# A change to a kernel

A Trainium2 kernel in raw Bass. Each change is traced through the code before it is run; then its result is given, and at the end why.

## The inputs

From the reference program:

~~~python
kernel_name = 'mk_adaln_d1_jaxref_r2_3463e7'
_drawn_inputs = setup_inputs
def setup_inputs(seed: int=0):
    np.random.seed(seed)
    _w = jnp.asarray
    def _L0_attn_setup():
        import jax, jax.numpy as jnp
        import numpy as np
        D_MODEL = 512
        N_HEAD = 16
        SEG = 128
        HEAD_DIM = D_MODEL // N_HEAD
        SCALE = 1.0 / HEAD_DIM ** 0.5
        key = jax.random.key(seed)
        ks = jax.random.split(key, 9)
        B, L, D = (4, 2048, D_MODEL)
        s = 1.0 / np.sqrt(D)
        x = jax.random.normal(ks[0], (B, L, D), dtype=jnp.float32)
        Wq = jax.random.uniform(ks[1], (D, D), jnp.float32, -s, s)
        bq = jax.random.uniform(ks[2], (D,), jnp.float32, -s, s)
        Wk = jax.random.uniform(ks[3], (D, D), jnp.float32, -s, s)
        bk = jax.random.uniform(ks[4], (D,), jnp.float32, -s, s)
        Wv = jax.random.uniform(ks[5], (D, D), jnp.float32, -s, s)
        bv = jax.random.uniform(ks[6], (D,), jnp.float32, -s, s)
        Wo = jax.random.uniform(ks[7], (D, D), jnp.float32, -s, s)
        bo = jax.random.uniform(ks[8], (D,), jnp.float32, -s, s)
        return {'x': x, 'Wq': Wq, 'bq': bq, 'Wk': Wk, 'bk': bk, 'Wv': Wv, 'bv': bv, 'Wo': Wo, 'bo': bo}
    _L0_attn_in = _L0_attn_setup()
    def _L0_ffn_setup():
        import jax, jax.numpy as jnp
        import numpy as np
        B, S, D, H, E = (8, 1024, 512, 2048, 16)
        key = jax.random.key(seed)
        ks = jax.random.split(key, 4)
        sd = 1.0 / np.sqrt(D).astype(np.float32)
        sh = 1.0 / np.sqrt(H).astype(np.float32)
        return {'x': jax.random.normal(ks[0], (B, S, D), jnp.float32), 'Wg': jax.random.normal(ks[1], (D, E), jnp.float32) * sd, 'bg': jnp.zeros((E,), jnp.float32), 'W1': jax.random.normal(ks[2], (E, D, H), jnp.float32) * sd, 'b1': jnp.zeros((E, H), jnp.float32), 'W2': jax.random.normal(ks[3], (E, H, D), jnp.float32) * sh, 'b2': jnp.zeros((E, D), jnp.float32)}
    _L0_ffn_in = _L0_ffn_setup()
    _L0_c = _w((lambda *s: np.random.randn(*s).astype(np.float32) * 0.05)(4, 512))
    _L0_wmod = _w((lambda *s: np.random.randn(*s).astype(np.float32) * 0.05)(512, 6 * 512) * 512 ** (-0.5))
    _d = {'L0_attn_x': _L0_attn_in['x'], 'L0_attn_Wq': _L0_attn_in['Wq'], 'L0_attn_bq': _L0_attn_in['bq'], 'L0_attn_Wk': _L0_attn_in['Wk'], 'L0_attn_bk': _L0_attn_in['bk'], 'L0_attn_Wv': _L0_attn_in['Wv'], 'L0_attn_bv': _L0_attn_in['bv'], 'L0_attn_Wo': _L0_attn_in['Wo'], 'L0_attn_bo': _L0_attn_in['bo'], 'L0_ffn_Wg': _L0_ffn_in['Wg'], 'L0_ffn_bg': _L0_ffn_in['bg'], 'L0_ffn_W1': _L0_ffn_in['W1'], 'L0_ffn_b1': _L0_ffn_in['b1'], 'L0_ffn_W2': _L0_ffn_in['W2'], 'L0_ffn_b2': _L0_ffn_in['b2'], 'L0_c': _L0_c, 'L0_wmod': _L0_wmod}
    _x0 = _d['L0_attn_x']
    _d['L0_attn_x'] = jax.random.normal(jax.random.fold_in(jax.random.key(seed), 1), (4, 2048, 512), dtype=_x0.dtype)
    del _x0
    return _d
def setup_inputs(seed=0):
    import zlib
    import numpy as np
    out = dict(_drawn_inputs(seed))
    spreads = {'L0_ffn_bg': (0.0, 0.466), 'L0_ffn_b1': (0.0, 0.8), 'L0_ffn_b2': (0.0, 0.8)}
    factors = {'L0_attn_bq': 25.503, 'L0_attn_bk': 64.0, 'L0_attn_bv': 6.748, 'L0_attn_bo': 7.74}
    for name, (base, spread) in spreads.items():
        noise = np.random.default_rng([zlib.crc32(name.encode()), seed]).standard_normal(out[name].shape)
        drawn = base * np.exp(spread * noise) if base else spread * noise
        out[name] = jnp.asarray(drawn.astype(out[name].dtype))
    for name, factor in factors.items():
        out[name] = (out[name] * factor).astype(out[name].dtype)
    return out
~~~

## The kernel

This version passes the check below. Parts that the changes do not touch are left out, as marked.

~~~python
from contextlib import ExitStack
import concourse.bass as bass
from concourse import mybir
F32 = mybir.dt.float32
F32R = mybir.dt.float32r
BF16 = mybir.dt.bfloat16
I32 = mybir.dt.int32
ACT = mybir.ActivationFunctionType
ALU = mybir.AluOpType
AX_X = mybir.AxisListType.X
P = 128
GS = 4
ROWS = GS * P
HEAD_DIM = 32
SCALE = HEAD_DIM ** -0.5
EPS = 1e-5
# ... lines 17 to 23 stand in the diff
        self.half, self.par, self.n = half, par, half * 2 + par
    def plus(self, k):
        q = self.par + k
        return Group(self.half + q // 2, q % 2)
def build_block(nc, x, wq, bq, wk, bk, wv, bv, wo, bo, wg, bg, w1, b1, w2, b2, cond, wmod, out):
    NBATCH, L, D = x.shape
    T = NBATCH * L
    KC = D // P
    NG = T // ROWS
    GPB = L // ROWS
    NSEG = T // P
    E = wg.shape[1]
# ... lines 36 to 40 left out
    assert D == 512 and ROWS == 512 and CAP == ROWS and KC == 4 and HC == 4 and NSEG == 64 and NB % 2 == 0
    x_rows = x.rearrange("b l d -> (b l) d")
    out_rows = out.rearrange("b l d -> (b l) d")
    mod_dram = nc.dram_tensor("mod_rows", (NBATCH, 7, D), F32, kind="Internal").ap()
    qc_dram = nc.dram_tensor("query_consts", (NBATCH, 1), F32, kind="Internal").ap()
    global_dram = nc.dram_tensor("global_rows", (NSEG, D), F32, kind="Internal").ap()
    h2_dram = nc.dram_tensor("h2_rows", (T, D), F32, kind="Internal").ap()
# ... lines 48 to 52 left out
    cursor = [base]
# ... lines 54 to 59 left out
    def keep(name, shape, dt):
        t, end = at(name, shape, dt, cursor[0])
        cursor[0] = end + (-end) % 32
        return t
    def region(kilobytes):
        start = cursor[0]
        cursor[0] += kilobytes * KB
        assert cursor[0] <= limit
        return start
    def over(start, *tensors):
        made = []
        for name, shape, dt in tensors:
            t, start = at(name, shape, dt, start)
            made.append(t)
        return made
    ident = keep("ident", [P, P], F32)
    tri = keep("tri", [P, P], BF16)
    ones = keep("ones", [P, P], BF16)
    seg_batch = keep("seg_batch", [NBATCH, NSEG], F32)
    QUAD = P // KC
    wg_s = keep("wg_s", [P, KC, QUAD], F32)
# ... lines 81 to 87 stand in the diff
    qc_bc = keep("qc_bc", [P, NBATCH], F32)
    half_neg = keep("half_neg", [P, GS], F32)
    count = keep("count", [P, E], BF16)
    over_tile = keep("over_tile", [P, GS, GS - 1], F32)
# ... lines 92 to 98 stand in the diff
     VE2, MN2, RS2, NR2, QC, QCS, QRAW) = (per_tok[:, i, :] for i in range(24))
    stats = [keep(f"stats{i}", [P, GS, 6], F32) for i in range(2)]
    mv = [keep(f"mv{i}", [P, GS, 2], F32) for i in range(2)]
    slot_i = [keep(f"slot_i{i}", [P, GS], I32) for i in range(2)]
    pay = [keep(f"pay{i}", [P, GS, 2], I32) for i in range(2)]
    sc_t = keep("sc_t", [P, KC, NBATCH], F32)
    bk_cols = keep("bk_cols", [P, KC, NBATCH], F32)
    sb_col, cb_col = sc_t, bk_cols
    q_const = keep("q_const", [P, 4], F32)
    q_const_g = keep("q_const_g", [NSEG, 1], F32)
    bv_pad = keep("bv_pad", [P, KC, QUAD], F32)
    quad_sum = keep("quad_sum", [P, NSEG], F32)
    tok_h = keep("tok_h", [P, GS], I32)
    tok_x = [keep(f"tok_x{i}", [P, GS], I32) for i in range(2)]
    tok_g = keep("tok_g", [P, GS], I32)
    gate_x = keep("gate_x", [P, GS], F32)
# ... lines 115 to 121 left out
    full = [P, KC, D]
# ... lines 123 to 129 left out
    u_hi, u_lo = over(r_u, ("u_hi", full, F32R), ("u_lo", full, F32R))
    h2 = over(r_h2, ("h2_0", full, F32), ("h2_1", full, F32))
# ... lines 132 to 138 stand in the diff
    wv_s, wo_s = over(r_u, ("wv_s", full, F32), ("wo_s", full, F32))
    *m_f, g_u = over(cursor[0], *((f"m_f{c}", [P, D], F32) for c in range(KC - 1)), ("g_u", [NSEG, D], F32))
# ... lines 141 to 151 left out
    modr, sc_rows = over(r_h2, ("modr", [NBATCH, 7, D], F32), ("sc_rows", [NBATCH, D], F32))
    g_x, g_a, g_b = over(r_p, ("g_x", [NSEG, D], F32), ("g_a", [NSEG, D], F32), ("g_b", [NSEG, D], F32))
    b1_rows, bo_row, bqk, hg_t = over(r_tab, ("b1_rows", [P, 2, P], F32), ("bo_row", [1, D], F32),
                                      ("bqk", [NBATCH, 2, D], F32), ("hg_t", [P, KC, NSEG], F32))
    g_ga, brow, u_row, gg_t = over(r_tab + 8 * KB, ("g_ga", [NSEG, D], F32), ("brow", [P, D], F32),
                                      ("u_row", [1, D], F32), ("gg_t", [P, KC, NSEG], F32))
    sg, pg, pg_t, table_init, sc_tmp, bias_rows, g_c, m_f3 = over(
        r_tab + 16 * KB, ("sg", [NSEG, NSEG], F32), ("pg", [NSEG, P], F32),
        ("pg_t", [NSEG, NSEG], F32), ("table_init", [P, E * CAP // P, 2], I32),
        ("sc_tmp", [NBATCH, D], F32), ("bias_rows", [3 * KC, P], F32),
        ("g_c", [NSEG, D], F32), ("m_f3", [P, D], F32))
# ... lines 163 to 185 left out
    big, (t1_last, pt_bank, lg_bank, pos_bank) = banks[:4], banks[4:]
    s_bank = big[3]
    y_bank, h_bank = banks[:4], banks[4:]
    def sem(name):
        return stack.enter_context(nc.semaphore(name))
    made = sem("made")
    ident_made = sem("ident_made")
    init_made = sem("init_made")
# ... lines 194 to 197 left out
    wg_in, bg_in, bo_in, bqk_in, b1_in = (sem(f"{k}_in") for k in ("wg", "bg", "bo", "bqk", "b1"))
# ... lines 199 to 219 left out
    pt_full, pt_hi_done, pt_split, av_full, av_taken = (sem(k) for k in (
        "pt_full", "pt_hi_done", "pt_split", "av_full", "av_taken"))
    x2_ready, ln2_step, ln2_ready, ln2_rstd, xn2_done, h2_ready = (sem(k) for k in (
        "x2_ready", "ln2_step", "ln2_ready", "ln2_rstd", "xn2_done", "h2_ready"))
# ... lines 224 to 232 stand in the diff
    table_in, index_step, tok_h_ready, tok_x_ready, gate_ready, gb_in = (sem(k) for k in (
        "table_in", "index_step", "tok_h_ready", "tok_x_ready", "gate_ready", "gb_in"))
# ... lines 235 to 248 left out
    sp_passed, pe_passed, act_passed, dve_passed, pool_passed = (sem(f"{k}_passed") for k in (
        "sp", "pe", "act", "dve", "pool"))
    def wait_past(eng, s, n):
        if not isinstance(n, int) or n > 0:
            eng.wait_ge(s, n)
    def stand_alone(eng, passed):
        eng.sem_inc(passed, 1)
    def chunk(k):
        return slice(k * P, (k + 1) * P)
    def batch_of(g):
        return g.n // GPB
    def group_rows(rows, g):
        return rows[bass.ds(g.n * ROWS, ROWS), :].rearrange("(s p) d -> p s d", p=P)
# ... lines 262 to 271 left out
    def quadrant(q, j, rows):
        return pro_bank(q)[j * QUAD:j * QUAD + rows, :]
    Z3, Z2, Z1, Z = (Group(NG // 2 - 2 + q // 2, q % 2) for q in range(4))
    POOL_MADE = 9
    KEY_STEP = 1 << 14
    FIRST_TAB = 16
# ... lines 278 to 283 stand in the diff
        elif b == 1:
            wait_past(eng, y_full, GS * e)
# ... lines 286 to 289 left out
    def _(sp):
# ... lines 291 to 296 left out
        for k in range(KC):
            sp.dma_start(wk_s[:, k, :], wk[chunk(k), :]).then_inc(wqk_in[k], 16)
            sp.dma_start(wq_s[:, k, :], wq[chunk(k), :]).then_inc(wqk_in[k], 16)
# ... lines 300 to 304 left out
        def load_wmod(m):
            sp.dma_start(wm_s[m][:], wmod[:, m * D:(m + 1) * D].rearrange("(c p) n -> p c n", p=P)) \
# ... lines 307 to 309 left out
        load_x(Group(0, 0))
        for i, b in enumerate((bq, bk)):
# ... lines 312 to 318 stand in the diff
        sp.dma_start(wg_s[:, :, 0:E], wg.rearrange("(c p) e -> p c e", p=P)).then_inc(wg_in, 16)
        sp.wait_ge(init_made, 2)
# ... lines 321 to 328 left out
        def spread(row, n):
            return mod_dram[:, row, :].unsqueeze(0).to_broadcast([n, NBATCH, D])
        for b in range(NBATCH):
            seg = slice(b * (NSEG // NBATCH), (b + 1) * (NSEG // NBATCH))
            sp.dma_start(g_b[seg, :], mod_dram[b:b + 1, VC, :].to_broadcast([NSEG // NBATCH, D])).then_inc(vcg_in, 16)
            sp.dma_start(q_const_g[seg, :], qc_dram[b:b + 1, :].to_broadcast([NSEG // NBATCH, 1])).then_inc(vcg_in, 16)
        sp.dma_start(vc_tab[:], spread(VC, P)).then_inc(tab_in, 16)
        sp.dma_start(qc_bc[:], qc_dram.rearrange("b a -> a b").to_broadcast([P, NBATCH])).then_inc(tab_in, 16)
# ... lines 337 to 399 left out
        sp.wait_ge(scattered[Z2.par], 16 * GS * Z2.half)
# ... lines 401 to 404 left out
        for par in range(2):
            sp.wait_ge(scattered[par], 16 * GS * (NG // 2))
        sp.dma_start(table[:], slots).then_inc(table_in, 16)
        sp.dma_start(b2_bc[:], b2[0:1, :].to_broadcast([P, D])).then_inc(b2_in, 16)
        def expert(e, first, last):
            for b in range(NB):
# ... lines 411 to 417 left out
                if b == 1 and not first:
                    sp.wait_ge(y_taken, 4 * e)
                    stand_alone(sp, sp_passed)
                    sp.dma_start(b2_bc[:], b2[bass.ds(e, 1), :].to_broadcast([P, D])).then_inc(b2_in, 16)
# ... lines 422 to 425 left out
        for par in range(2):
# ... lines 427 to 430 left out
    def _(pe):
# ... lines 432 to 561 left out
        for i, row in enumerate((SB, CB)):
            for k in range(KC):
                at_col = (i * KC + k) * NBATCH
                last = pe.transpose(pro_bank(SCOL)[:, at_col:at_col + NBATCH], modr[:, row, chunk(k)],
                                    ident[0:NBATCH, 0:NBATCH])
        product(SCOL, last)
        def summary_probs():
            pe.wait_ge(gsum_prob, 1)
            bank_free(PGT)
            product(PGT, pe.transpose(pro_bank(PGT)[:, 0:NSEG], pg[:], ident[0:NSEG, 0:NSEG]))
# ... lines 572 to 575 left out
        def summary_rows():
            pe.wait_ge(brow_ready, 1)
            pe.wait_ge(pro_evac, PGT + 1)
            bank_free(TG)
            pe.matmul(pro_bank(TG)[0:NSEG, :], pg_t[:], g_u[:], start=True, stop=False)
# ... lines 581 to 589 stand in the diff
                      count[:].unsqueeze(1).to_broadcast([P, GS, E]), start=False, stop=False)
            for s in range(GS - 1):
                last = pe.matmul(pos_bank[:, (s + 1) * E:GS * E].rearrange("p (s e) -> p s e", e=E), ones[:],
# ... lines 593 to 602 stand in the diff
            last.then_inc(pt_full, 1)
        def attend(g, s):
            split3(pe, big[s][:, :], pt_hi[:, s, :], pt_lo[:, s, :], u_hi[:, s, :], u_lo[:, s, :], True, True) \
                .then_inc(av_full, 1)
        def values(s):
            for k in range(KC):
# ... lines 609 to 620 stand in the diff
                for k in range(KC):
                    last = pe.matmul(bank[:, chunk(s)], gt[:, k, chunk(s)], ht[g.par][:, k, chunk(s)],
                                     start=(k == 0), stop=(k == KC - 1))
            last.then_inc(s_full, 1)
# ... lines 625 to 649 stand in the diff
            for s in range(GS):
                pe.wait_ge(u_split, 4 * Z.n + s + 1)
                attend(Z, s)
            pe.wait_ge(h2_ready, 4 * Z1.n + 4)
            for k in range(KC):
                pe.wait_ge(x2_ready, 4 * Z.n + k + 1)
                for s in range(GS):
                    last = pe.transpose(big[k][:, chunk(s)], h2[Z1.par][:, s, chunk(k)], ident[:])
                last.then_inc(h2t_full, 1)
            quarters(Z1)
            def first_slots(which):
# ... lines 661 to 664 left out
                                         start=(which == 0 and s == 0 and part == 0),
                                         stop=(which == 2 and s == GS - 1 and part == 1))
# ... lines 667 to 675 stand in the diff
                    if s == GS - 1:
# ... lines 677 to 685 stand in the diff
            first_slots(2)
        def iteration(i, cur, prev, prev2, nxt, prev3, last_turn=False):
            n = i.n
            p1, p2 = i.plus(-1), i.plus(-2)
# ... lines 690 to 702 stand in the diff
                pe.wait_ge(h2_ready, 4 * p2.n + 4)
                for k in range(KC):
# ... lines 705 to 708 left out
                    for s in range(GS):
                        last = pe.transpose(big[(k + 2) % 4][:, chunk(s)], h2[p2.par][:, s, chunk(k)], ident[:])
                    last.then_inc(h2t_full, 1)
            if prev3:
                ranks(i.plus(-3))
            if g_tiles:
                if prev2:
                    pe.wait_ge(h2t_done, 4 * p2.n + 1)
# ... lines 717 to 720 left out
            if g_tiles:
                if prev2:
                    pe.wait_ge(h2t_done, 4 * p2.n + 2)
                elif prev:
                    pe.wait_ge(exp_done, 4 * p1.n + 4)
                g_tile(i, 3)
            if prev:
                pe.wait_ge(u_split, 4 * p1.n + 4)
                pe.wait_ge(pt_split, p1.n + 1)
                if prev2:
                    pe.wait_ge(h2t_done, 4 * p2.n + 4)
# ... lines 732 to 895 left out
        pe.wait_ge(route, RT * NG)
# ... lines 897 to 904 left out
    def _(act):
        def copy_out(q, dst, src, scale=1.0):
            act.wait_ge(pro_full, q + 1)
            act.activation(dst, src, ACT.Copy, scale=scale).then_inc(pro_evac, 1)
        for k in range(KC):
            act.wait_ge(wqk_in[k], 32)
            act.activation(wk_hi[:, k, :], wk_s[:, k, :], ACT.Copy).then_inc(pro_hi_done, 1)
            act.activation(wq_hi[:, k, :], wq_s[:, k, :], ACT.Copy).then_inc(pro_hi_done, 1)
# ... lines 913 to 915 left out
        for k in range(KC):
            act.activation(wv_hi[:, k, :], wv_s[:, k, :], ACT.Copy).then_inc(pro_hi_done, 1)
# ... lines 918 to 922 left out
        act.wait_ge(init_made, DVE_MADE)
        act.activation(bv_pad[:, :, 0], pro_bank(BCOL)[:, 2 * KC:3 * KC], ACT.Copy)
        act.activation(bk_cols[:], pro_bank(BCOL)[:, KC:2 * KC].unsqueeze(2).to_broadcast([P, KC, NBATCH]),
                       ACT.Copy).then_inc(pro_evac, 1)
# ... lines 927 to 948 left out
        def empty_u(g, s):
            act.wait_ge(u_full, 4 * g.n + s + 1)
            act.activation(u_hi[:, s, :], big[s][:, :], ACT.Copy).then_inc(u_hi_done, 1)
# ... lines 952 to 979 left out
        act.activation(cb_col[:].rearrange("p k b -> p (k b)"), pro_bank(SCOL)[:, KC * NBATCH:2 * KC * NBATCH], ACT.Copy)
# ... lines 981 to 986 left out
        def exps(g, bank):
            act.wait_ge(negb_ready, g.n + 1)
            for s in range(GS):
# ... lines 990 to 1000 stand in the diff
        def normalise2(g, s):
            act.activation(h2[g.par][:, s, :], xr[g.par][:, s, :], ACT.Identity, bias=NR2[:, s:s + 1],
                           scale=RS2[:, s:s + 1]).then_inc(xn2_done, 1)
        def empty_scaled(s):
# ... lines 1005 to 1010 stand in the diff
        def last_turns():
# ... lines 1012 to 1018 stand in the diff
                               ident[:].unsqueeze(1).to_broadcast([P, KC, P]), ACT.Copy, scale=0.0) \
                    .then_inc(xh_cleared, 1)
            exps(Z, t1_last)
            router_exp(Z2)
            act.wait_ge(ln2_rstd, 2 * Z1.n + 2)
            normalise2(Z1, 0)
            normalise2(Z1, 1)
            empty_scaled(0)
            empty_scaled(1)
            normalise2(Z1, 2)
            probs_high(Z)
            empty_scaled(2)
            normalise2(Z1, 3)
# ... lines 1032 to 1034 left out
            columns1(2)
            columns1(3)
# ... lines 1037 to 1053 stand in the diff
            p1, p2 = i.plus(-1), i.plus(-2)
            g_tiles = cur and not (isinstance(n, int) and n == 0)
            if prev:
                exps(p1, s_bank)
            if prev3:
                router_exp(i.plus(-3))
            if g_tiles:
# ... lines 1061 to 1066 stand in the diff
                                   bias=sb_col[:, k, bass.ds(batch_of(p2), 1)]).then_inc(h2t_done, 1)
            if g_tiles:
# ... lines 1069 to 1084 left out
            empty_u(i, 3)
            if nxt:
# ... lines 1087 to 1094 stand in the diff
        iteration(Group(1, 1), True, True, True, True, True)
        with act.Fori(2, NG // 2 - 1) as half:
            for par in range(2):
                iteration(Group(half, par), True, True, True, True, True)
        iteration(Z1, True, True, True, True, True)
        iteration(Z, True, True, True, False, True, True)
        last_turns()
        def w2_high(n, e, b):
            act.wait_ge(w2_in[b % 2], 16 * (NB // 2 * e + b // 2 + 1))
            results_done(act, e, b)
            act.activation(w2_hi[b % 2][:], raw[2 * (b % 2) + 1][:], ACT.Copy).then_inc(w2_hi_done, 1)
        def w1_high(n, e, b):
            act.wait_ge(w1_in[b % 2], 16 * (NB // 2 * e + b // 2 + 1))
            wait_past(act, h1_full, 4 * n - 4)
            act.activation(w1_hi[b % 2][:], raw[2 * (b % 2)][:], ACT.Copy).then_inc(w1_hi_done, 1)
        def relu(e, b, j):
# ... lines 1111 to 1115 left out
            stand_alone(act, act_passed)
# ... lines 1117 to 1119 left out
        def rows_high(e):
            for k in range(KC):
                act.wait_ge(bt_full, 4 * e + k + 1)
                act.activation(bt_hi[:, k, :], h_bank[k][:, :], ACT.Copy).then_inc(bt_hi_done, 1)
        for k in range(KC):
            act.wait_ge(half_full, k + 1)
            act.activation(bt_hi[:, k, 2 * P:4 * P], y_bank[k][:, 2 * P:4 * P], ACT.Copy).then_inc(half_hi, 1)
        for k in range(KC):
            act.wait_ge(bt_full, k + 1)
            act.activation(bt_hi[:, k, 0:2 * P], y_bank[k][:, 0:2 * P], ACT.Copy).then_inc(bt_hi_done, 1)
        def expert(e, first, last):
            for b in range(NB):
# ... lines 1132 to 1136 left out
                elif not last:
# ... lines 1138 to 1151 left out
    def _(dve):
        dve.memset(wg_s[:], 0.0).then_inc(wg_cleared, 1)
        dve.memset(table_init[:, :, 0:1], NO_TOKEN).then_inc(init_made, 1)
        dve.memset(table_init[:, :, 1:2], 0).then_inc(init_made, 1)
        dve.memset(count[:], 0.0).then_inc(init_made, 1)
        dve.memset(pg[:], 0.0).then_inc(init_made, 1)
        dve.memset(half_neg[:], -0.5).then_inc(init_made, 1)
        dve.memset(bv_pad[:], 0.0).then_inc(init_made, 1)
        dve.memset(quad_sum[:], 0.0).then_inc(init_made, 1)
# ... lines 1161 to 1166 stand in the diff
                .then_inc(split_made, 1)
            dve.wait_ge(pro_hi_done, 2 * k + 2)
            dve.tensor_tensor(wq_lo[:, k, :], wq_s[:, k, :], wq_hi[:, k, :].bitcast(F32), ALU.subtract) \
                .then_inc(split_made, 1)
        dve.wait_ge(sc_step, 1)
        dve.tensor_scalar(sc_tmp[:], sc_tmp[:], 1.0, None, ALU.add).then_inc(sc_step, 1)
# ... lines 1173 to 1176 left out
        def half_stats(g, lo):
# ... lines 1178 to 1185 left out
            dve.tensor_scalar(VE2[:, both], mv[1][:, both, 1], EPS, None, ALU.add).then_inc(ln2_ready, 1)
            dve.tensor_scalar(MN2[:, both], mv[1][:, both, 0], -1.0, None, ALU.mult).then_inc(ln2_ready, 1)
        def layer_stats(g, rows, step, ready, per_step, st, mvt, ve, mn, used, parts=P, segs=GS):
            used()
            for s in range(segs):
                dve.bn_stats(st[0:parts, s, :], rows[:, s, :]).then_inc(step, 1)
            dve.wait_ge(step, per_step * g + segs)
            stand_alone(dve, dve_passed)
            for s in range(segs):
                dve.bn_aggr(mvt[0:parts, s, :], st[0:parts, s, :]).then_inc(step, 1)
            dve.wait_ge(step, per_step * g + 2 * segs)
            dve.tensor_scalar(ve[0:parts, 0:segs], mvt[0:parts, 0:segs, 1], EPS, None, ALU.add).then_inc(ready, 1)
            dve.tensor_scalar(mn[0:parts, 0:segs], mvt[0:parts, 0:segs, 0], -1.0, None, ALU.mult).then_inc(ready, 1)
# ... lines 1199 to 1202 left out
        def split_weights(q, src, hi, lo, cast):
            for c in range(KC):
# ... lines 1205 to 1207 left out
                dve.tensor_tensor(lo[:, c, :], src[c], hi[:, c, :].bitcast(F32), ALU.subtract).then_inc(split_made, 1)
# ... lines 1209 to 1263 left out
        dve.tensor_tensor(hg, hg, each_summary(0), ALU.add).then_inc(hg_step, 1)
# ... lines 1265 to 1274 left out
        link(dve.tensor_scalar(modr[:, CB, :], modr[:, CB, :], 1.0, None, ALU.add))
# ... lines 1276 to 1283 left out
        dve.reduce_max(MX[0:NSEG, 0:1], sg[:], AX_X).then_inc(gsum_step, 1)
        dve.wait_ge(gsum_step, 5)
        dve.scalar_tensor_tensor(out=MXC[0:NSEG, 0:1], in0=MX[0:NSEG, 0:1], scalar=SCALE, in1=q_const[0:NSEG, 3:4],
                                 op0=ALU.mult, op1=ALU.add).then_inc(gsum_step, 1)
        dve.wait_ge(gsum_step, 6)
        dve.tensor_tensor(NEGB[0:NSEG, 0:1], q_const[0:NSEG, 3:4], MXC[0:NSEG, 0:1], ALU.subtract).then_inc(gsum_negb, 1)
# ... lines 1290 to 1294 left out
        dve.wait_ge(bo_in, 16)
        dve.tensor_tensor(brow[0:1, :], brow[0:1, :], bo_row[:], ALU.add).then_inc(brow_ready, 1)
# ... lines 1297 to 1322 stand in the diff
            f = 5 * which
# ... lines 1324 to 1330 stand in the diff
                .then_inc(first_step, 1)
            dve.wait_ge(first_step, f + 1)
            dve.scalar_tensor_tensor(out=key, in0=V_MIN, scalar=float(KEY_STEP), in1=part, op0=ALU.mult, op1=ALU.add) \
# ... lines 1334 to 1337 left out
            dve.tensor_tensor(first_pick[:, which, :, 1, :], first_tile[:], segment.unsqueeze(2).to_broadcast([P, GS, GS]),
                              ALU.mult).then_inc(first_step, 1)
            dve.wait_ge(first_step, f + 3)
            dve.tensor_tensor(first_sel[:, which, :, :], slot_no[:].unsqueeze(1).to_broadcast([P, GS, P]),
                              key.unsqueeze(2).to_broadcast([P, GS, P]), ALU.is_equal).then_inc(first_ready, 1)
        def first_index():
            dve.wait_ge(first_full, 1)
            dve.wait_ge(first_step, FIRST_TAB)
            dve.tensor_tensor(tok_h[:], t1_last[:, 0:GS], first_f[:, 0, :], ALU.add).then_inc(tok_h_ready, 1)
# ... lines 1347 to 1388 stand in the diff
            dve.wait_ge(s_full, g.n + 1)
            dve.reduce_max(MX, bank[:, :].rearrange("p (s t) -> p s t", t=P), AX_X).then_inc(mx_step, 1)
            dve.wait_ge(mx_step, 2 * g.n + 1)
            dve.wait_ge(qc_ready, g.n + 1)
            dve.scalar_tensor_tensor(out=MXC, in0=MX, scalar=SCALE, in1=QCS2[g.par], op0=ALU.mult, op1=ALU.add) \
                .then_inc(mx_step, 1)
            dve.wait_ge(mx_step, 2 * g.n + 2)
            dve.tensor_tensor(NEGB, QCS2[g.par], MXC, ALU.subtract).then_inc(negb_ready, 1)
        def probabilities(g):
# ... lines 1398 to 1400 left out
            dve.tensor_tensor(prob[:], prob[:], PREC.unsqueeze(2).to_broadcast([P, GS, P]), ALU.mult) \
                .then_inc(prob_ready, 1)
        def probs_low(g):
            dve.wait_ge(pt_hi_done, g.n + 1)
            dve.tensor_tensor(pt_lo[:].rearrange("p s t -> p (s t)"), pt_bank[:, :],
                              pt_hi[:].rearrange("p s t -> p (s t)").bitcast(F32), ALU.subtract).then_inc(pt_split, 1)
# ... lines 1407 to 1421 left out
        def last_residual(s):
            dve.wait_ge(av_full, 4 * Z.n + s + 1)
            dve.tensor_tensor(xr[Z.par][:, s, :], xr[Z.par][:, s, :], big[s][:, :], ALU.add).then_inc(x2_ready, 1)
# ... lines 1425 to 1428 left out
        def last_turns():
# ... lines 1430 to 1450 left out
            dve.wait_ge(x2_stored[Z1.par], 16 * (Z1.half + 1))
# ... lines 1452 to 1457 left out
        def iteration(i, cur, prev, prev2, nxt, prev3, last_turn=False):
            n = i.n
            p1, p2, p3 = i.plus(-1), i.plus(-2), i.plus(-3)
# ... lines 1461 to 1531 left out
        def result_rows(e):
            for i in range(GS):
# ... lines 1534 to 1538 left out
                dve.tensor_tensor(yo[:, j, :], y_bank[j][:, :], b2_bc[:], ALU.add).then_inc(y_taken, 1)
# ... lines 1540 to 1547 left out
        def add_results(e):
            dve.wait_ge(xo_in, 16 * GS * (e + 1))
            for i in range(GS):
                q, j = 4 * e + i, GS - 1 - i
                dve.wait_ge(y_scaled, q + 1)
                dve.tensor_tensor(yo[:, j, :], yo[:, j, :], xo[:, j, :], ALU.add).then_inc(y_ready, 1)
        def last_rows(e):
# ... lines 1555 to 1562 left out
            for j in range(GS):
                dve.wait_ge(bias_step, j + 1)
                dve.tensor_tensor(xo[:, j, :], xo[:, j, :], yo[:, j, :], ALU.add).then_inc(bias_step, 1)
            for i in range(GS):
# ... lines 1567 to 1572 left out
                dve.tensor_tensor(yo[:, j, :], yo[:, j, :], xo[:, j, :], ALU.add).then_inc(y_ready, 1)
# ... lines 1574 to 1577 left out
        def first_low_piece(j, done):
            dve.tensor_tensor(w1_lo[0][:, :, chunk(j)], raw[0][:, :, chunk(j)], w1_hi[0][:, :, chunk(j)].bitcast(F32),
                              ALU.subtract).then_inc(done, 1)
# ... lines 1581 to 1594 left out
        def expert_tables():
# ... lines 1596 to 1599 left out
            for b in range(2, NBATCH + 1):
                dve.wait_ge(index_step, b)
                dve.scalar_tensor_tensor(out=batch_f[:, b - 1, :], in0=tok_f[:], scalar=float(L * b),
                                         in1=batch_f[:, b - 2, :], op0=ALU.is_ge, op1=ALU.add).then_inc(index_step, 1)
# ... lines 1604 to 1652 left out
    def _(pool):
        pool.memset(ident[:], 0.0).then_inc(ident_made, 1)
# ... lines 1655 to 1675 left out
        pool.wait_ge(init_made, DVE_MADE)
        def inverse_root(g, ready, step, ve, mn, rs, nr, parts=P, segs=GS):
# ... lines 1678 to 1681 left out
            pool.tensor_tensor(nr[0:parts, 0:segs], mn[0:parts, 0:segs], rs[0:parts, 0:segs], ALU.mult).then_inc(step, 1)
        def normalise1(g):
# ... lines 1684 to 1686 left out
            for s in range(GS):
                pool.tensor_scalar(xa[g.par][:, s, :], xa[g.par][:, s, :], RS1[:, s:s + 1], NR1[:, s:s + 1], ALU.mult,
                                   ALU.add).then_inc(xn_done, 1)
# ... lines 1690 to 1701 left out
        def scatter(g):
            pool.wait_ge(route, RT * g.n + RT)
# ... lines 1704 to 1718 left out
        def store_h2(g):
# ... lines 1720 to 1722 left out
            pool.dma_start(group_rows(h2_dram, g), h2[g.par][:], accum_op=ALU.add).then_inc(h2_stored[g.par], 16)
        def last_turns():
# ... lines 1725 to 1740 left out
            for lo in (0, 2):
                pool.wait_ge(h2_ready, 4 * Z.n + lo + 2)
                pool.dma_start(group_rows(h2_dram, Z)[:, lo:lo + 2, :], xr[Z1.par][:, lo:lo + 2, :],
                               accum_op=ALU.add).then_inc(h2_stored[Z.par], 16)
            pool.wait_ge(first_in, 16)
            scatter(Z2)
            pool.wait_ge(h2_stored[Z1.par], 16 * (Z1.half + 1))
# ... lines 1748 to 1752 left out
        def add_global(g):
# ... lines 1754 to 1756 left out
            pool.dma_start(xr[g.par][:], part, accum_op=ALU.add).then_inc(xr_summed[g.par], 16)
# ... lines 1758 to 1801 left out
        for par in range(2):
# ... lines 1803 to 1834 left out
~~~

## The check

Each version is built for the chip and then run in the instruction-level simulator with its race detector on. The run must end, and the outputs must be finite and agree with the reference within bounds. A version can fail by a data race, a semaphore race, a deadlock, NaN or inf, wrong values, a read of memory that it has not written, or a refusal by the build. The simulator fills memory that was never written with NaN and refuses most reads of bytes that still belong to an earlier tile. The race detector takes semaphore waits and drains, with what follows from them, as order. Queue order serves between TensorE's matmuls and transposes, except in the row-tile case below; on another engine it does not order a compute instruction's write after an earlier compute instruction's read, whatever the distance. It also counts as data races, when nothing orders them, two engines on one PSUM bank and 32-partition quadrant, reads included; two matmuls from different row tiles of one tiling mode into one bank and quadrant; and two Pool instructions in which different Q7 cores both read or both write the same 16 partitions, the cores being counted from each operand's start partition. A wait on an engine's compute instruction covers its earlier compute instructions. Most reads of SBUF or PSUM bytes last written under another tensor's name are refused, padding included.

## Change 1, to the kernel above

~~~diff
--- before.py
+++ after.py
@@ -17,7 +17,7 @@
 GATE_FLOOR = 0.25
 NO_SLOT = 1 << 20
 FAR_BELOW = -3.0e38
-RT = 20
+RT = 19
 SA, CA, GA, SB, CB, GB, VC = range(7)
 class Group:
     def __init__(self, half, par):
@@ -81,7 +81,8 @@
     b1_col = keep("b1_col", [P, E * H // P], F32)
     tokids = keep("tokids", [P, NSEG], I32)
     eidx = keep("eidx", [P, GS, E], F32)
-    bg_bc = keep("bg_bc", [P, E], F32)
+    bg_row = keep("bg_row", [1, GS, E], F32)
+    one_row = keep("one_row", [1, P], F32)
     mod_col = keep("mod_col", [P, 2, KC, NBATCH], F32)
     u_col = keep("u_col", [P, KC], F32)
     bias_col = keep("bias_col", [P, 3 * KC], F32)
@@ -92,7 +93,7 @@
     tile_ends = keep("tile_ends", [P, GS, GS - 1], F32)
     expert_rows = keep("expert_rows", [1, E + 1], I32)
     onehot = keep("onehot", [P, GS, E], BF16)
-    lg, lg_d, lg_v, lg_e, lg_r = (keep(f"lg{i}", [P, GS, E], F32) for i in range(5))
+    lg_d, lg_v, lg_e, lg_r = (keep(f"lg{i}", [P, GS, E], F32) for i in range(4))
     osum = keep("osum", [P, E], F32)
     per_tok = keep("per_tok", [P, 24, GS], F32)
     (LG_MX, V_MIN, RANK, OVER, SLOT_A, SLOT_B, TILE, LG_SUM, MX, MXC, NEGB, PSUMS, PREC, VE1, MN1, RS1, NR1,
@@ -132,7 +133,7 @@
     h2t, = over(r_h2t, ("h2t", full, F32))
     seg_sq = [P, GS, P]
     prob, pt_hi, pt_lo = over(r_p, ("prob", seg_sq, F32), ("pt_hi", seg_sq, F32R), ("pt_lo", seg_sq, F32R))
-    logit_parts, qc_junk = over(cursor[0], ("logit_parts", [P, ROWS], F32), ("qc_junk", [P, D], F32))
+    qc_junk, = over(cursor[0], ("qc_junk", [P, D], F32))
     batch_rows = [P, NBATCH, D]
     ga_tab, cb_tab, sb_tab, vc_tab = over(r_tab, *((f"{k}_tab", batch_rows, F32) for k in ("ga", "cb", "sb", "vc")))
     wq_s, wk_s = over(r_xr, ("wq_s", full, F32), ("wk_s", full, F32))
@@ -224,9 +225,7 @@
     x2_stored = [sem(f"x2_stored{i}") for i in range(2)]
     shift_stored = [sem(f"shift_stored{i}") for i in range(2)]
     h2_stored = [sem(f"h2_stored{i}") for i in range(2)]
-    h2t_full, h2t_done, parts_full, parts_out, lg_full = (sem(k) for k in (
-        "h2t_full", "h2t_done", "parts_full", "parts_out", "lg_full"))
-    lg_step = sem("lg_step")
+    h2t_full, h2t_done, lg_full = (sem(k) for k in ("h2t_full", "h2t_done", "lg_full"))
     route, route_exp, pos_full = (sem(k) for k in ("route", "route_exp", "pos_full"))
     scattered = [sem(f"scattered{i}") for i in range(2)]
     count_full, rows_counted = sem("count_full"), sem("rows_counted")
@@ -278,6 +277,8 @@
     NO_TOKEN = T
     SPLIT_WV, SPLIT_M, SPLIT_WO, SPLIT_V = 2 * KC, 3 * KC, 4 * KC, 5 * KC
     DVE_MADE = 7
+    DVE_ROW = DVE_MADE + KC + 1
+    logits = lg_bank[:, 0:GS * E]
     def results_done(eng, e, b):
         if b == 0:
             wait_past(eng, g2_done, (NB - 1) * e)
@@ -312,7 +313,8 @@
             sp.dma_start(bqk[:, i, :], b.rearrange("(a d) -> a d", a=1).to_broadcast([NBATCH, D])).then_inc(bqk_in, 16)
         sp.dma_start(g_x[:], x_rows.rearrange("(n p) d -> n p d", p=P)[:, 0, :]).then_inc(summ_in, 16)
         sp.dma_start(bo_row[:], bo.rearrange("(a d) -> a d", a=1)).then_inc(bo_in, 16)
-        sp.dma_start(bg_bc[:], bg.rearrange("(a d) -> a d", a=1).to_broadcast([P, E])).then_inc(bg_in, 16)
+        sp.dma_start(bg_row[:], bg.rearrange("(a b e) -> a b e", a=1, b=1).to_broadcast([1, GS, E])) \
+            .then_inc(bg_in, 16)
         sp.dma_start(b1_rows[:], b1.rearrange("e (c p) -> (e c) p", p=P).rearrange("(t r) p -> r t p", r=P)) \
             .then_inc(b1_in, 16)
         sp.wait_ge(wg_cleared, 1)
@@ -581,9 +583,11 @@
             product(TG, pe.matmul(pro_bank(TG)[0:NSEG, :], quad_sum[:], brow[:], start=False, stop=True))
         pe.wait_ge(split_made, SPLIT_V + KC)
         pe.wait_ge(wg_in, 16)
+        pe.wait_ge(bg_in, 16)
+        pe.wait_ge(init_made, DVE_ROW)
         pe.wait_ge(made, POOL_MADE)
         def ranks(g):
-            pe.wait_ge(route, RT * g.n + 6)
+            pe.wait_ge(route, RT * g.n + 5)
             flat = onehot[:].rearrange("p s e -> p (s e)")
             pe.matmul(pos_bank[:, 0:GS * E], tri[:], flat, start=True, stop=False)
             pe.matmul(pos_bank[:, 0:GS * E].rearrange("p (s e) -> p s e", e=E), ones[:],
@@ -593,10 +597,6 @@
                                  onehot[:, s:s + 1, :].to_broadcast([P, GS - 1 - s, E]),
                                  start=False, stop=(s == GS - 2))
             last.then_inc(pos_full, 1)
-        def turn_parts():
-            for s in range(GS):
-                last = pe.transpose(pt_bank[:, chunk(s)], logit_parts[:, chunk(s)], ident[:])
-            last.then_inc(lg_full, 1)
         def turn_probs():
             for s in range(GS):
                 last = pe.transpose(pt_bank[:, chunk(s)], prob[:, s, :], ident[:])
@@ -609,12 +609,18 @@
                 last = split3(pe, big[s][:, :], ht_hi[:, k, chunk(s)], ht_lo[:, k, chunk(s)], v_hi[:, k, :],
                               v_lo[:, k, :], k == 0, k == KC - 1)
             last.then_inc(u_full, 1)
+        def quarters(g):
+            wait_past(pe, route, RT * (g.n - 1) + 2)
+            pe.matmul(logits, one_row[:], bg_row[:].rearrange("a s e -> a (s e)"), start=True, stop=False)
+            for k in range(KC):
+                pe.wait_ge(h2t_done, 4 * g.n + k + 1)
+                for s in range(GS):
+                    last = pe.matmul(logits[:, s * E:(s + 1) * E], h2t[:, k, chunk(s)], wg_s[:, k, 0:E],
+                                     start=False, stop=(k == KC - 1 and s == GS - 1))
+            last.then_inc(lg_full, 1)
         def router(g):
             pe.wait_ge(h2t_done, 4 * g.n + 4)
-            for k in range(KC):
-                last = pe.matmul(lg_bank[k * QUAD:(k + 1) * QUAD, :], wg_s[:, k, :], h2t[:, k, :],
-                                 start=True, stop=True)
-            last.then_inc(parts_full, 1)
+            quarters(g)
         def scores(g, bank):
             pe.wait_ge(gt_done, 4 * g.n + 4)
             for s in range(GS):
@@ -625,25 +631,15 @@
         def keep_busy(times, bank):
             for _ in range(times):
                 pe.matmul(bank[:, :], ident[:], ga_tab[:, 0, :], start=True, stop=True)
-        def quarters(g):
-            for k in range(KC):
-                pe.wait_ge(h2t_done, 4 * g.n + k + 1)
-                last = pe.matmul(lg_bank[k * QUAD:(k + 1) * QUAD, :], wg_s[:, k, :], h2t[:, k, :],
-                                 start=True, stop=True)
-            last.then_inc(parts_full, 1)
         def last_turns():
             scores(Z, t1_last)
             router(Z2)
             for s in range(GS):
                 pe.wait_ge(av_taken, 4 * Z1.n + s + 1)
                 values(s)
-                if s == 0:
-                    pe.wait_ge(parts_out, Z2.n + 1)
-                    turn_parts()
-                elif s == 1:
+                if s == 1:
                     ranks(Z2)
                 elif s == 2:
-                    pe.wait_ge(lg_step, Z2.n + 1)
                     pe.wait_ge(prob_ready, Z.n + 1)
                     turn_probs()
             pe.wait_ge(pt_split, Z.n + 1)
@@ -667,9 +663,6 @@
                 if which == 2:
                     last.then_inc(first_full, 1)
             for s in range(GS):
-                if s == 2:
-                    pe.wait_ge(parts_out, Z1.n + 1)
-                    turn_parts()
                 pe.wait_ge(xn2_done, 4 * Z.n + s + 1)
                 for k in range(KC):
                     last = pe.transpose(big[k][:, chunk(s)], h2[Z.par][:, s, chunk(k)], ident[:])
@@ -677,9 +670,6 @@
                         last.then_inc(h2t_full, 1)
             quarters(Z)
             ranks(Z1)
-            pe.wait_ge(parts_out, Z.n + 1)
-            pe.wait_ge(lg_step, Z1.n + 1)
-            turn_parts()
             first_slots(0)
             first_slots(1)
             ranks(Z)
@@ -690,13 +680,6 @@
             g_tiles = cur and not (isinstance(n, int) and n == 0)
             if g_tiles:
                 g_tile(i, 0)
-            if prev3:
-                pe.wait_ge(parts_out, i.plus(-3).n + 1)
-                if prev2:
-                    pe.wait_ge(pt_split, p2.n + 1)
-                stand_alone(pe, pe_passed)
-                wait_past(pe, lg_step, i.plus(-3).n)
-                turn_parts()
             if g_tiles:
                 g_tile(i, 1)
             if prev2:
@@ -990,11 +973,8 @@
                 act.activation(prob[:, s, :], bank[:, chunk(s)], ACT.Exp, bias=NEGB[:, s:s + 1], scale=SCALE,
                                accum_out=PSUMS[:, s:s + 1]).then_inc(exp_done, 1)
         def router_exp(g):
-            act.wait_ge(route, RT * g.n + 3)
+            act.wait_ge(route, RT * g.n + 2)
             act.activation(lg_e[:], lg_d[:], ACT.Exp).then_inc(route_exp, 1)
-        def empty_parts(g):
-            act.wait_ge(parts_full, g.n + 1)
-            act.activation(logit_parts[:], lg_bank[:, :], ACT.Copy).then_inc(parts_out, 1)
         def probs_high(g):
             act.wait_ge(pt_full, g.n + 1)
             act.activation(pt_hi[:].rearrange("p s t -> p (s t)"), pt_bank[:, :], ACT.Copy).then_inc(pt_hi_done, 1)
@@ -1005,6 +985,7 @@
             act.wait_ge(u_scaled, s + 1)
             act.activation(u_hi[:, s, :], big[s][:, :], ACT.Copy).then_inc(u_hi_done, 1)
         def columns1(k):
+            act.wait_ge(lg_full, Z1.n)
             act.wait_ge(h2t_full, 4 * Z1.n + k + 1)
             act.activation(h2t[:, k, :], big[k][:, :], ACT.Identity,
                            bias=sb_col[:, k, batch_of(Z1):batch_of(Z1) + 1]).then_inc(h2t_done, 1)
@@ -1012,7 +993,6 @@
             act.wait_ge(w1_in[0], 16)
             act.wait_ge(gt_full, 4 * NG)
             act.activation(w1_hi[0][:], raw[0][:], ACT.Copy).then_inc(w1_hi_done, 1)
-            empty_parts(Z2)
             act.wait_ge(s_full, NG)
             for j in range(GS):
                 act.activation(xh[:, j, :].rearrange("p (a b) -> p a b", b=P),
@@ -1037,17 +1017,16 @@
             act.wait_ge(ln2_rstd, 2 * Z.n + 2)
             normalise2(Z, 0)
             normalise2(Z, 1)
-            empty_parts(Z1)
             act.wait_ge(ln2_rstd, 2 * Z.n + 4)
             normalise2(Z, 2)
             normalise2(Z, 3)
+            act.wait_ge(lg_full, Z.n)
             for k in range(KC):
                 act.wait_ge(h2t_full, 4 * Z.n + k + 1)
                 act.activation(h2t[:, k, :], big[k][:, :], ACT.Identity,
                                bias=sb_col[:, k, batch_of(Z):batch_of(Z) + 1],
                                scale=cb_col[:, k, batch_of(Z):batch_of(Z) + 1]).then_inc(h2t_done, 1)
             router_exp(Z1)
-            empty_parts(Z)
             router_exp(Z)
         def iteration(i, cur, prev, prev2, nxt, prev3, last_turn=False):
             n = i.n
@@ -1061,6 +1040,7 @@
                 add_u(i, 0)
                 add_u(i, 1)
             if prev2:
+                wait_past(act, lg_full, p2.n)
                 for k in range(KC):
                     act.wait_ge(h2t_full, 4 * p2.n + k + 1)
                     act.activation(h2t[:, k, :], big[(k + 2) % 4][:, :], ACT.Identity,
@@ -1087,8 +1067,6 @@
                 modulate(i.plus(1))
             if prev:
                 normalise2(p1, 3)
-            if prev2:
-                empty_parts(p2)
         iteration(Group(0, 0), True, False, False, True, False)
         iteration(Group(0, 1), True, True, False, True, False)
         iteration(Group(1, 0), True, True, True, True, False)
@@ -1161,6 +1139,7 @@
         dve.wait_ge(init_made, DVE_MADE)
         for k in range(KC):
             dve.memset(quad_sum[k * QUAD:k * QUAD + 1, :], 1.0).then_inc(init_made, 1)
+        dve.memset(one_row[:], 1.0).then_inc(init_made, 1)
         for k in range(KC):
             dve.wait_ge(pro_hi_done, 2 * k + 1)
             dve.tensor_tensor(wk_lo[:, k, :], wk_s[:, k, :], wk_hi[:, k, :].bitcast(F32), ALU.subtract) \
@@ -1297,26 +1276,21 @@
         dve.wait_ge(pro_evac, TG + 1)
         dve.tensor_tensor(g_ga[:], g_a[:], g_b[:], ALU.mult).then_inc(g_gated, 1)
         dve.wait_ge(pro_evac, PRO_END)
-        dve.wait_ge(bg_in, 16)
         dve.wait_ge(made, POOL_MADE)
         tok4 = [P, GS, E]
         def route_logits(g):
             r = RT * g.n
             dve.wait_ge(lg_full, g.n + 1)
-            parts = pt_bank[:, :].rearrange("p (s k e) -> p s e k", k=KC, e=QUAD)
-            dve.tensor_reduce(lg[:], parts[:, :, 0:E, :], AX_X, ALU.add).then_inc(lg_step, 1)
-            dve.wait_ge(lg_step, g.n + 1)
-            dve.tensor_tensor(lg[:], lg[:], bg_bc[:].unsqueeze(1).to_broadcast(tok4), ALU.add).then_inc(route, 1)
+            by_row = logits.rearrange("p (s e) -> p s e", e=E)
+            dve.reduce_max(LG_MX, by_row, AX_X).then_inc(route, 1)
             dve.wait_ge(route, r + 1)
-            dve.reduce_max(LG_MX, lg[:], AX_X).then_inc(route, 1)
+            dve.tensor_tensor(lg_d[:], by_row, LG_MX.unsqueeze(2).to_broadcast(tok4), ALU.subtract).then_inc(route, 1)
             dve.wait_ge(route, r + 2)
-            dve.tensor_tensor(lg_d[:], lg[:], LG_MX.unsqueeze(2).to_broadcast(tok4), ALU.subtract).then_inc(route, 1)
-            dve.wait_ge(route, r + 3)
             dve.scalar_tensor_tensor(out=lg_v[:], in0=lg_d[:], scalar=0.0, in1=eidx[:], op0=ALU.is_ge,
                                      op1=ALU.mult).then_inc(route, 1)
+            dve.wait_ge(route, r + 3)
+            dve.tensor_reduce(V_MIN, lg_v[:], AX_X, ALU.min).then_inc(route, 1)
             dve.wait_ge(route, r + 4)
-            dve.tensor_reduce(V_MIN, lg_v[:], AX_X, ALU.min).then_inc(route, 1)
-            dve.wait_ge(route, r + 5)
             dve.tensor_tensor(onehot[:], lg_v[:], V_MIN.unsqueeze(2).to_broadcast(tok4), ALU.is_equal) \
                 .then_inc(route, 1)
         def first_rows(g, which):
@@ -1324,7 +1298,7 @@
             key, part = first_key[:, 2 * which, :], first_key[:, 2 * which + 1, :]
             segment = place[:, GS * which:GS * which + GS]
             dve.wait_ge(made, POOL_MADE + 4)
-            dve.wait_ge(route, RT * g.n + 12)
+            dve.wait_ge(route, RT * g.n + 11)
             dve.scalar_tensor_tensor(out=part, in0=TILE, scalar=-float(P), in1=RANK, op0=ALU.mult, op1=ALU.add) \
                 .then_inc(first_step, 1)
             dve.tensor_tensor(first_tile[:], TILE.unsqueeze(2).to_broadcast([P, GS, GS]), tile_no[:], ALU.is_equal) \
@@ -1347,42 +1321,42 @@
         def route_slots(g, which=None):
             r = RT * g.n
             dve.wait_ge(pos_full, g.n + 1)
-            dve.wait_ge(route, r + 6)
+            dve.wait_ge(route, r + 5)
             dve.tensor_tensor(lg_r[:], pos_bank[:, 0:GS * E].rearrange("p (s e) -> p s e", e=E), onehot[:], ALU.mult) \
                 .then_inc(route, 1)
+            dve.wait_ge(route, r + 6)
+            dve.reduce_sum(RANK, lg_r[:], AX_X).then_inc(route, 1)
             dve.wait_ge(route, r + 7)
-            dve.reduce_sum(RANK, lg_r[:], AX_X).then_inc(route, 1)
-            dve.wait_ge(route, r + 8)
             dve.tensor_scalar(OVER, RANK, float(CAP), float(NO_SLOT), ALU.is_ge, ALU.mult).then_inc(route, 1)
             dve.tensor_tensor(over_tile[:], RANK.unsqueeze(2).to_broadcast([P, GS, GS - 1]), tile_ends[:], ALU.is_ge) \
                 .then_inc(route, 1)
-            dve.wait_ge(route, r + 9)
+            dve.wait_ge(route, r + 8)
             dve.scalar_tensor_tensor(out=SLOT_A, in0=RANK, scalar=float(GS), in1=OVER, op0=ALU.mult, op1=ALU.add) \
                 .then_inc(route, 1)
-            dve.wait_ge(route, r + 10)
+            dve.wait_ge(route, r + 9)
             dve.reduce_sum(TILE, over_tile[:], AX_X).then_inc(route, 1)
             if which is not None:
                 first_rows(g, which)
             if which == 2:
                 dve.wait_ge(first_in, 16)
                 dve.tensor_copy(first_f[:, 0, :], first_tab[:, :, 0]).then_inc(first_step, 1)
-            dve.wait_ge(route, r + 11)
+            dve.wait_ge(route, r + 10)
             dve.scalar_tensor_tensor(out=SLOT_B, in0=V_MIN, scalar=float(CAP), in1=SLOT_A, op0=ALU.mult, op1=ALU.add) \
                 .then_inc(route, 1)
-            dve.wait_ge(route, r + 13)
+            dve.wait_ge(route, r + 12)
             dve.scalar_tensor_tensor(out=SLOT_A, in0=TILE, scalar=1.0 - GS * P, in1=SLOT_B, op0=ALU.mult, op1=ALU.add) \
                 .then_inc(route, 1)
             if which == 2:
                 first_index()
-            dve.wait_ge(route, r + 14)
+            dve.wait_ge(route, r + 13)
             wait_past(dve, scattered[g.par], 16 * GS * g.half)
             dve.tensor_scalar(slot_i[g.par][:], SLOT_A, float(E * CAP), None, ALU.add).then_inc(route, 1)
             dve.tensor_reduce(osum[:], onehot[:].rearrange("p s e -> p e s"), AX_X, ALU.add).then_inc(route, 1)
-            dve.wait_ge(route, r + 16)
+            dve.wait_ge(route, r + 15)
             dve.tensor_tensor(count[:], count[:], osum[:], ALU.add).then_inc(route, 1)
             dve.wait_ge(route_exp, g.n + 1)
             dve.reduce_sum(LG_SUM, lg_e[:], AX_X).then_inc(route, 1)
-            dve.wait_ge(route, r + 18)
+            dve.wait_ge(route, r + 17)
             dve.reciprocal(pay[g.par][:, :, 1].bitcast(F32), LG_SUM).then_inc(route, 1)
             dve.tensor_copy(pay[g.par][:, :, 0], tokids[:, bass.ds(g.n * GS, GS)]).then_inc(route, 1)
         def largest(g, bank):
~~~

### Trace

1. The diff, hunk by hunk.
- RT 20 to 19.
- bg_bc replaced by bg_row [1,4,16] and one_row [1,128]; lg and logit_parts dropped; qc_junk moves to cursor[0].
- Semaphores parts_full, parts_out, lg_step dropped; DVE_ROW and `logits = lg_bank[:, 0:GS * E]` added.
- bg DMA goes to bg_row.
- PE prologue waits bg_in and init_made DVE_ROW; ranks waits +5.
- turn_parts dropped; quarters now makes token-major logits in lg_bank; router calls it.
- PE last turns and iteration lose the turn_parts blocks with their parts_out, lg_step and pt_split waits.
- ACT: router_exp waits +2; empty_parts dropped; lg_full waits precede writes of h2t.
- DVE: memset of one_row; route_logits reads PSUM; every route count falls by one.

2. Are the route counts whole? In route_logits: LG_MX 1, lg_d 2, lg_v 3, V_MIN 4, onehot 5. In route_slots: lg_r 6, RANK 7, OVER 8, over_tile 9, SLOT_A 10, TILE 11, SLOT_B 12, SLOT_A 13, slot_i 14, osum 15, count 16, LG_SUM 17, reciprocal 18, token copy 19. That equals RT = 19. OVER is read after `r + 8`, over_tile after `r + 9`, SLOT_A after `r + 10`, TILE and SLOT_B after `r + 12`, osum after `r + 15`, LG_SUM after `r + 17`. first_rows waits 11, which is TILE. ACT reads lg_d after 2 and PE reads onehot after 5. Each matches its producer.

3. Who writes the new operands? The seven memsets bring init_made to 7, the four quad_sum rows to 11, one_row to 12. DVE_ROW = 7 + 4 + 1 = 12, so the PE wait covers one_row under its own name. bg_row is filled by one DMA of 16 increments and PE waits `bg_in` first; its source repeats only the s dimension, and [1,4,16] is written whole. The wg_in wait stays. DVE no longer reads a bias, so its dropped bg_in wait guards nothing.

4. Is the matmul arithmetic right? The first has lhsT [1,128] and rhs [1,64], giving [128,64] with bg[e] in each (s,e). Then h2t[:, k, chunk(s)] is [128 features, 128 tokens] against wg_s[:, k, 0:16], giving [128,16] at columns 16s to 16s+15. Over k = 0..3 this sums all 512 features. All operands are F32. The start flag clears the bits of the whole bank on four quadrants, as the PSUM page of the Trainium skill states, and that same matmul sets all 64 columns; sixteen matmuls without start then add. No second start falls inside the group. K=1 and K=128 both start at row 0, so these are not two different row tiles of one mode. The output is 256 bytes of one bank.

5. Can the DVE reads be legal and ordered? reduce_max has one PSUM input; the subtract has one PSUM and one SBUF input. Both follow lg_full ≥ n+1. Can PE overwrite logits early? `wait_past(pe, route, RT * (g.n - 1) + 2)`: n=0 gives -17, skipped, with no earlier logits; n=1 gives 2; n=8 gives 135; n=15 gives 268. Count 2 of the former group is lg_d, the last reader of lg_bank. It also keeps PE and DVE off the bank together.

6. Is h2t overwritten while PE reads it? The old order was ACT's parts_full wait. Now iteration waits lg_full ≥ p2.n: skipped for p2=0, 1 for p2=1, so groups up to p2-1 have finished. With NG=16, columns1 waits 14 (group 13 done) and the last loop waits 15 (group 14 done). The last matmul raises lg_full, so all reads are covered.

7. Does a new wait close a cycle? In an iteration PE passes ranks(p3), needing RT*p3+5, and the later router(p2) needs only +2 of that group; the exact place of router in iteration is left out, but last_turns starts with scores(Z, t1_last) and router(Z2), whose wait concerns group 12, ranked in iteration Z. quarters(Z1) waits 19*13+2 after ranks(Z2) has already waited +5. quarters(Z) waits 19*14+2, from route_logits(Z1), which needs lg_full 15 from quarters(Z1), earlier on PE. Could DVE need quarters(Z) first? route_logits(Z) does, and so does route_slots(Z1), whose pos_full comes from ranks(Z1), after quarters(Z) on PE; route_logits(Z1), which raises route to 19*14+2, needs neither. ACT's columns for Z need lg_full 15 and transposes already issued, both before quarters(Z). Part of DVE's last_turns is left out; the printed dependencies form no cycle.

8. What did the removed PE waits also guard? pt_bank is now used only for the probabilities among the printed calls. Does turn_probs(p1) overwrite data DVE still subtracts for p2? The preceding iteration holds `pe.wait_ge(pt_split, p1.n + 1)`, which is that p2, before the next turn_probs. For Z, iteration(Z) waited group 14. Closed.

9. parts_out also told PE that ACT had ended the previous iteration, just before g_tile(i,1) writes a big bank. Is a guard lost? For i=1 and i=2, `if prev3` was false, and the same g_tile(i,0), g_tile(i,1) pair followed the preceding iteration's values in the same banks. g_tile's body is left out, but any guard of that transition must already exist outside the removed block. Later banks have printed waits on h2t_done +1 and +2.

10. Did empty_parts guard other ACT writes? empty_u waits u_full, covering earlier PE reads of u_hi and ht; probs_high waits pt_full, after the last attend and prob transpose; normalise2 rewrites an h2 parity whose PE transposes ACT met through h2t_full. t1_last before first_slots: quarters(Z) waits h2t_done of Z, raised by ACT after exps(Z), and those follow DVE's negb_ready.

11. qc_junk now lies over m_f0 instead of m_f1. m_f0 comes first in the split, so an order that frees m_f1 frees m_f0, though the junk writer is left out. Persistent space grows by 256+512-64-256 = 448 bytes while the tail overlay keeps 6 KiB of m_f and 2 KiB of g_u; the total cannot be formed. The keep_busy calls and their bank are left out.

12. Weighing: counts, operands, bank reuse and h2t reuse all close. The riskiest new access is the bias matmul starting over lg_bank while DVE may still read the prior group; it is closed by `wait_past(pe, route, RT * (g.n - 1) + 2)`. The remaining doubt is left-out lines and space. The forecast is a pass.

Verdict before the run: it passes the check (chance of passing: 82 in 100).

### Result

The version passed the check.

## Why change 1 passed

A near version failed with a data race:

~~~text
PsumBankConflict: PSUM bank conflict (core 0): DVE READ(bank6) and the earlier PE WRITE(bank6) both use PSUM bank 6, partitions 0-31, and nothing orders them: the earlier instruction is PE instruction #3093 and engine DVE is only synchronized with PE instructions through #3076.
Prior Instruction I-2600 :  PE Matmult wait:S[route]>=249 out=[dt.float32@bank6_set+64:[[512, 128], [1, 64]]] in=[dt.float32@bg_row_57_set:[[64, 1], [1, 64]], dt.float32@one_row_58_set:[[128, 1], [1, 128]]] start_tensor_calc=True stop_tensor_calc=False tile_size=(32, 128) tile_position=(0, 0) 
[cut]
~~~

From that version to this one:

~~~diff
--- before.py
+++ after.py
@@ -279,6 +279,5 @@
     DVE_MADE = 7
     DVE_ROW = DVE_MADE + KC + 1
-    def logits_of(g):
-        return lg_bank[:, g.par * GS * E:(g.par + 1) * GS * E]
+    logits = lg_bank[:, 0:GS * E]
     def results_done(eng, e, b):
         if b == 0:
@@ -612,10 +611,10 @@
             last.then_inc(u_full, 1)
         def quarters(g):
-            wait_past(pe, route, RT * (g.n - 2) + 2)
-            pe.matmul(logits_of(g), one_row[:], bg_row[:].rearrange("a s e -> a (s e)"), start=True, stop=False)
+            wait_past(pe, route, RT * (g.n - 1) + 2)
+            pe.matmul(logits, one_row[:], bg_row[:].rearrange("a s e -> a (s e)"), start=True, stop=False)
             for k in range(KC):
                 pe.wait_ge(h2t_done, 4 * g.n + k + 1)
                 for s in range(GS):
-                    last = pe.matmul(logits_of(g)[:, s * E:(s + 1) * E], h2t[:, k, chunk(s)], wg_s[:, k, 0:E],
+                    last = pe.matmul(logits[:, s * E:(s + 1) * E], h2t[:, k, chunk(s)], wg_s[:, k, 0:E],
                                      start=False, stop=(k == KC - 1 and s == GS - 1))
             last.then_inc(lg_full, 1)
@@ -1283,8 +1282,8 @@
             r = RT * g.n
             dve.wait_ge(lg_full, g.n + 1)
-            logits = logits_of(g).rearrange("p (s e) -> p s e", e=E)
-            dve.reduce_max(LG_MX, logits, AX_X).then_inc(route, 1)
+            by_row = logits.rearrange("p (s e) -> p s e", e=E)
+            dve.reduce_max(LG_MX, by_row, AX_X).then_inc(route, 1)
             dve.wait_ge(route, r + 1)
-            dve.tensor_tensor(lg_d[:], logits, LG_MX.unsqueeze(2).to_broadcast(tok4), ALU.subtract).then_inc(route, 1)
+            dve.tensor_tensor(lg_d[:], by_row, LG_MX.unsqueeze(2).to_broadcast(tok4), ALU.subtract).then_inc(route, 1)
             dve.wait_ge(route, r + 2)
             dve.scalar_tensor_tensor(out=lg_v[:], in0=lg_d[:], scalar=0.0, in1=eidx[:], op0=ALU.is_ge,
~~~

The easiest place to break is `quarters(g)`, where PE starts a new group's logits in `lg_bank` while DVE may still read the previous group's. `wait_past(pe, route, RT * (g.n - 1) + 2)` closes it: count 2 of the previous group is `lg_d`, the last DVE read of that bank. In the other direction, DVE reads only after `lg_full`.

The near version alternated column halves by parity and waited for `RT * (g.n - 2) + 2`. Its message prints `route>=249`, which is 19*13+2, so the writer is the bias matmul of group 15, at column offset 64. The DVE read is not printed. It is likely `route_logits` of group 14: the 16 transposes for Z lie between the end of `quarters(Z1)` and this matmul, which fits #3076 and #3093. The passing version waits for 268 there.

Disjoint columns did not help. The deciding rule is in the check and the message: two engines on one PSUM bank and 32-partition quadrant must be ordered. The Trainium skill's PSUM page says the same of the chip, disjoint columns included.

Group 15 is exposed because `quarters(Z)` precedes `ranks(Z1)`. `quarters(Z1)` follows `ranks(Z2)`, whose wait at +5 already covers group 13's reads.

The trace in hindsight. The forecast was right. Step 5 decided it: it named the wait, computed 268 for group 15, and said that the wait keeps PE and DVE off the bank together. Step 7 adds why that wait closes no cycle. Recounted, RT = 19, `DVE_ROW` = 12, the `lg_full` waits of 14 and 15, and the 448 bytes of growth all hold. 

Step 9 rested on the left-out body of `g_tile` and on an analogy with groups 1 and 2, whose preceding iterations had no `prev2` work. Step 11 rested on the unseen writer of `qc_junk` and on a space total that could not be formed. For the simulator and the build, the pass settles those doubts and the left-out part of DVE's `last_turns`; the chip was not run.

To carry over. When matmul output that another engine reads is reused across turns, check that the PE wait covers the last read of the whole bank and quadrant, since separate columns do not keep the engines apart. Test it at the tail, where a neighbouring wait such as the one in `ranks` may come too late to help.
